# MLP phase: placing the closing second-bias add of the last token group on the Vector engine instead of GPSIMD

A Trainium2 kernel in raw Bass, reviewed for correctness before it was run.

## The reference

~~~python
import numpy as np
import jax
import jax.numpy as jnp
def _softmax(x, axis=-1):
    return jax.nn.softmax(x, axis=axis)
def _gelu(x):
    return jax.nn.gelu(x, approximate=True)
def _silu(x):
    return jax.nn.silu(x)
def _sigmoid(x):
    return jax.nn.sigmoid(x)
def _layernorm(x, axis=-1, eps=1e-05):
    m = jnp.mean(x, axis=axis, keepdims=True)
    v = jnp.var(x, axis=axis, keepdims=True)
    return (x - m) / jnp.sqrt(v + eps)
def _scatter_add(tgt, idx, src, axis=0):
    return tgt.at[idx].add(src)
def _segment_sum(src, seg, n):
    return jax.ops.segment_sum(src, seg, n)
kernel_name = 'mk_recurrent_d1_jaxref_r8_f1a464'
def setup_inputs(seed: int=0):
    np.random.seed(seed)
    _w = jnp.asarray
    def _L0_attn_setup():
        import jax, jax.numpy as jnp
        import numpy as np
        HIDDEN = 256
        HEADS = 16
        HEAD_DIM = HIDDEN // HEADS
        NEG = -10000000000.0
        key = jax.random.key(seed)
        k1, k2, k3 = jax.random.split(key, 3)
        x = jax.random.normal(k1, (2, 256, HIDDEN), dtype=jnp.float32)
        w_qkv = jax.random.normal(k2, (HIDDEN, 3 * HIDDEN), dtype=jnp.float32) / np.sqrt(HIDDEN)
        w_out = jax.random.normal(k3, (HIDDEN, HIDDEN), dtype=jnp.float32) / np.sqrt(HIDDEN)
        return {'x': x, 'w_qkv': w_qkv, 'w_out': w_out}
    _L0_attn_in = _L0_attn_setup()
    def _L0_ffn_setup():
        import jax, jax.numpy as jnp
        import numpy as np
        N_BLOCKS = 6
        DIM = 256
        HIDDEN = 4 * DIM
        LN_EPS = 1e-05
        W_SCALE = 0.02
        def _block(x, w1, b1, w2, b2):
            h = jax.nn.gelu(jnp.einsum('bsd,hd->bsh', x, w1) + b1, approximate=False)
            return jnp.einsum('bsh,dh->bsd', h, w2) + b2 + x
        def _layernorm(x, g, b):
            mu = jnp.mean(x, axis=-1, keepdims=True)
            var = jnp.mean(jnp.square(x - mu), axis=-1, keepdims=True)
            return (x - mu) * jax.lax.rsqrt(var + LN_EPS) * g + b
        key = jax.random.key(seed)
        ks = jax.random.split(key, 4)
        x = jax.random.normal(ks[0], (4, 256, DIM), dtype=jnp.float32)
        W1 = jax.random.normal(ks[1], (N_BLOCKS, HIDDEN, DIM), dtype=jnp.float32) * W_SCALE
        B1 = jnp.zeros((N_BLOCKS, HIDDEN), dtype=jnp.float32)
        W2 = jax.random.normal(ks[2], (N_BLOCKS, DIM, HIDDEN), dtype=jnp.float32) * W_SCALE
        B2 = jnp.zeros((N_BLOCKS, DIM), dtype=jnp.float32)
        LN_G = jnp.ones((N_BLOCKS - 1, DIM), dtype=jnp.float32)
        LN_B = jnp.zeros((N_BLOCKS - 1, DIM), dtype=jnp.float32)
        return {'x': x, 'W1': W1, 'B1': B1, 'W2': W2, 'B2': B2, 'LN_G': LN_G, 'LN_B': LN_B}
    _L0_ffn_in = _L0_ffn_setup()
    _d = {'L0_attn_x': _L0_attn_in['x'], 'L0_attn_w_qkv': _L0_attn_in['w_qkv'], 'L0_attn_w_out': _L0_attn_in['w_out'], 'L0_ffn_W1': _L0_ffn_in['W1'], 'L0_ffn_B1': _L0_ffn_in['B1'], 'L0_ffn_W2': _L0_ffn_in['W2'], 'L0_ffn_B2': _L0_ffn_in['B2'], 'L0_ffn_LN_G': _L0_ffn_in['LN_G'], 'L0_ffn_LN_B': _L0_ffn_in['LN_B']}
    _x0 = _d['L0_attn_x']
    _d['L0_attn_x'] = jax.random.normal(jax.random.fold_in(jax.random.key(seed), 1), (4, 1024, 256), dtype=_x0.dtype)
    del _x0
    return _d
def reference(L0_attn_x, L0_attn_w_qkv, L0_attn_w_out, L0_ffn_W1, L0_ffn_B1, L0_ffn_W2, L0_ffn_B2, L0_ffn_LN_G, L0_ffn_LN_B):
    def _L0_attn_ref(x, w_qkv, w_out):
        import jax, jax.numpy as jnp
        import numpy as np
        HIDDEN = 256
        HEADS = 16
        HEAD_DIM = HIDDEN // HEADS
        NEG = -10000000000.0
        b, s, _ = x.shape
        qkv = x @ w_qkv
        qkv = qkv.reshape(b, s, 3, HEADS, HEAD_DIM)
        q, k, v = (qkv[:, :, 0], qkv[:, :, 1], qkv[:, :, 2])
        scale = jnp.sqrt(jnp.float32(HEAD_DIM)).astype(x.dtype)
        q = q / scale
        scores = jnp.einsum('bqhd,bkhd->bhqk', q, k)
        causal_mask = jnp.arange(s)[:, None] >= jnp.arange(s)[None, :]
        scores = jnp.where(causal_mask[None, None], scores, NEG)
        attn = jax.nn.softmax(scores, axis=-1)
        out = jnp.einsum('bhqk,bkhd->bqhd', attn, v).reshape(b, s, HIDDEN)
        return out @ w_out
    def _L0_ffn_ref(x, W1, B1, W2, B2, LN_G, LN_B):
        import jax, jax.numpy as jnp
        import numpy as np
        N_BLOCKS = 6
        DIM = 256
        HIDDEN = 4 * DIM
        LN_EPS = 1e-05
        W_SCALE = 0.02
        def _block(x, w1, b1, w2, b2):
            h = jax.nn.gelu(jnp.einsum('bsd,hd->bsh', x, w1) + b1, approximate=False)
            return jnp.einsum('bsh,dh->bsd', h, w2) + b2 + x
        def _layernorm(x, g, b):
            mu = jnp.mean(x, axis=-1, keepdims=True)
            var = jnp.mean(jnp.square(x - mu), axis=-1, keepdims=True)
            return (x - mu) * jax.lax.rsqrt(var + LN_EPS) * g + b
        for i in range(N_BLOCKS):
            x = _block(x, W1[i], B1[i], W2[i], B2[i])
            if i < N_BLOCKS - 1:
                x = _layernorm(x, LN_G[i], LN_B[i])
        return x
    x = L0_attn_x
    xn = _layernorm(x, axis=-1)
    s = _L0_attn_ref(xn, L0_attn_w_qkv, L0_attn_w_out)
    g = _silu(_L0_ffn_ref(xn, L0_ffn_W1, L0_ffn_B1, L0_ffn_W2, L0_ffn_B2, L0_ffn_LN_G, L0_ffn_LN_B))
    x = x + s * g
    return x
_drawn_inputs = setup_inputs
def setup_inputs(seed=0):
    import zlib
    import numpy as np
    out = dict(_drawn_inputs(seed))
    spreads = {'L0_ffn_B1': (0.0, 0.8),
     'L0_ffn_B2': (0.0, 0.363),
     'L0_ffn_LN_G': (1.0, 0.568),
     'L0_ffn_LN_B': (0.0, 0.443)}
    factors = {}
    for name, (base, spread) in spreads.items():
        noise = np.random.default_rng([zlib.crc32(name.encode()), seed]).standard_normal(out[name].shape)
        drawn = base * np.exp(spread * noise) if base else spread * noise
        out[name] = jnp.asarray(drawn.astype(out[name].dtype))
    for name, factor in factors.items():
        out[name] = (out[name] * factor).astype(out[name].dtype)
    return out
~~~

## The kernel before

This version passed the check below.

Parts that the change does not touch are left out, as marked.

~~~python
from contextlib import ExitStack
import concourse.bass as bass
from concourse import mybir
F32 = mybir.dt.float32
F32R = mybir.dt.float32r
BF16 = mybir.dt.bfloat16
ALU = mybir.AluOpType
ACT = mybir.ActivationFunctionType
AX_X = mybir.AxisListType.X
P = 128
BATCH, SEQ, DIM = 4, 1024, 256
TOK = BATCH * SEQ
HEADS, HD = 16, 16
HALVES = DIM // P
GT = 512
TILES = GT // P
GROUPS = TOK // GT
PAIRS = GROUPS // 2
BLOCKS = 6
HID = 4 * DIM
CH = HID // P
EPS = 1e-5
HG = 4
QT = SEQ // P
BANK = 512
PARTS = 3
STACK = 6 * HD
ROWS = STACK + PARTS
EARLY = 10
TURN = 6
DVE_COLUMN, DVE_START = 2.5, 150
ACT_COLUMN, ACT_START = 2.0, 500
TO_OTHER, TO_TENSOR = 600, 380
LOADS = 12
OUT_DMAS = HG
OT = 4
NEG = -1.0e30
class Bufs:
    def __init__(self, nc, ctx):
        self.nc, self.ctx = nc, ctx
    def sb(self, name, shape, dt=F32):
        return self.ctx.enter_context(self.nc.sbuf_tensor(name, shape, dt))
    def ps(self, name, shape, dt=F32):
        return self.ctx.enter_context(self.nc.psum_tensor(name, shape, dt))
    def sem(self, name):
        return self.ctx.enter_context(self.nc.semaphore(name))
# ... lines 47 to 80 left out
def project(nc, x, wqkv, scratch, keep):
    qd, kd, vd = scratch["q"], scratch["k"], scratch["v"]
    xth, xtl, xres, y, ident = keep["xth"], keep["xtl"], keep["xres"], keep["y"], keep["ident"]
    with ExitStack() as ctx:
# ... lines 85 to 194 left out
        def _(dve):
# ... lines 196 to 198 left out
            def statistics(g, u, n):
# ... lines 200 to 207 left out
                dve.wait_ge(mean_done, g + 1)
                nc.vector.tensor_scalar(var[u][:], mv[u][:, :, 1], EPS, None, ALU.add).then_inc(var_ready, 1)
            def norm(g, u, n):
                dve.wait_ge(transposed, g + 1)
# ... lines 212 to 307 left out
            pe.wait_ge(ident_ready, 2)
            def transpose(g, u):
                pe.wait_ge(normed, g + 3)
                pe.wait_ge(low_done, g + 1)
                for c in range(HALVES):
                    for j in range(TILES):
                        i = nc.tensor.transpose(tr_ps[:, c, j * P:(j + 1) * P], y[u][:, j, c * P:(c + 1) * P], ident[:])
                i.then_inc(transposed, 1)
            transpose(0, 0)
            pe.wait_ge(w_split, 1)
            def body(p, last):
                for u in range(2):
                    g = 2 * p + u
                    pe.wait_ge(low_done, g + 2)
                    for m in range(4):
                        if m == 2 and not (last and u == 1):
                            transpose(g + 1, 1 - u)
                        pe.wait_ge(rest_done, 4 * g + m + 1)
                        cols = slice(P * m, P * m + P)
                        for c in range(HALVES):
                            for w, t in ((wh, gth), (wh, gtl), (wl, gth)):
                                i = nc.tensor.matmul(qk_ps[m][:], w[:, c, cols], t[u][:, c, :],
                                                     start=(c == 0 and w is wh and t is gth),
                                                     stop=(c == HALVES - 1 and w is wl))
                        i.then_inc(qk_done, 1)
                    pe.wait_ge(v_copied, g + 1)
                    for j in range(TILES):
                        for c in range(HALVES):
                            for t, w in ((gth, wh), (gth, wl), (gtl, wh)):
                                first = c == 0 and t is gth and w is wh
                                i = nc.tensor.matmul(v_ps[:, j, :], t[u][:, c, j * P:(j + 1) * P],
                                                     w[:, c, 2 * DIM:3 * DIM], start=(first and j % 2 == 0),
                                                     stop=(c == HALVES - 1 and t is gtl), skip_group_check=True)
                    i.then_inc(v_done, 1)
            pairs(pe, body)
def mlp(nc, w1t, w2t, b1, b2, ln_g, ln_b, scratch, keep):
    fd = scratch["f"]
    xth, xtl, xres, y, ident = keep["xth"], keep["xtl"], keep["xres"], keep["y"], keep["ident"]
    SLOTS = BLOCKS * GROUPS
    with ExitStack() as ctx:
        b = Bufs(nc, ctx)
        raw1 = [b.sb(f"m_raw1{u}", [P, HALVES, P]) for u in range(2)]
        raw2 = [b.sb(f"m_raw2{u}", [P, DIM]) for u in range(2)]
        w1h = [keep["shared"][0][:].rearrange("p (c n) -> p c n", c=HALVES), b.sb("m_w1h1", [P, HALVES, HID], F32R)]
        w1l = [keep["shared"][1][:].rearrange("p (c n) -> p c n", c=HALVES), b.sb("m_w1l1", [P, HALVES, HID], F32R)]
        w2h = [keep["shared"][2][:].rearrange("p (c n) -> p c n", c=CH), b.sb("m_w2h1", [P, CH, DIM], F32R)]
        w2l = [keep["shared"][3][:].rearrange("p (c n) -> p c n", c=CH), b.sb("m_w2l1", [P, CH, DIM], F32R)]
        b1s = [b.sb(f"m_b1s{u}", [P, CH]) for u in range(2)]
        b2s = [b.sb(f"m_b2s{u}", [P, 1, DIM]) for u in range(2)]
        lng = [b.sb(f"m_lng{u}", [P, DIM]) for u in range(2)]
        lnb = [b.sb(f"m_lnb{u}", [P, DIM]) for u in range(2)]
        hid = [b.sb(f"m_hid{k}", [P, GT]) for k in range(2)]
        hidh = [b.sb(f"m_hidh{k}", [P, GT], F32R) for k in range(4)]
        hidl = [b.sb(f"m_hidl{k}", [P, GT], F32R) for k in range(4)]
        stats = b.sb("m_stats", [P, TILES, 6])
        mv = b.sb("m_mv", [P, TILES, 2])
        var = b.sb("m_var", [P, TILES])
        rstd = b.sb("m_rstd", [P, TILES])
        h_ps = [b.ps(f"m_h_ps{k}", [P, GT]) for k in range(2)]
        y_ps = [b.ps(f"m_y_ps{u}", [P, TILES, DIM]) for u in range(2)]
        tr_ps = b.ps("m_tr_ps", [P, HALVES, GT])
        raw_loaded = [b.sem(f"m_raw_loaded{u}") for u in range(2)]
        bias_loaded = [b.sem(f"m_bias_loaded{u}") for u in range(2)]
        ln_loaded = [b.sem(f"m_ln_loaded{u}") for u in range(2)]
        w_high, w_split = b.sem("m_w_high"), b.sem("m_w_split")
        w1_done, gelu_done, low_done = b.sem("m_w1_done"), b.sem("m_gelu_done"), b.sem("m_low_done")
        w2_done, y_added, b2_added = b.sem("m_w2_done"), b.sem("m_y_added"), b.sem("m_b2_added")
        stats_done, mean_done, var_ready = b.sem("m_stats_done"), b.sem("m_mean_done"), b.sem("m_var_ready")
        rstd_ready, scaled, x_ready = b.sem("m_rstd_ready"), b.sem("m_scaled"), b.sem("m_x_ready")
        transposed, xth_done, xtl_done = b.sem("m_transposed"), b.sem("m_xth_done"), b.sem("m_xtl_done")
        xres_done, passed = b.sem("m_xres_done"), b.sem("m_passed")
        f_stored = [b.sem(f"m_f_stored{u}") for u in range(2)]
        stacks_loaded, piece_done, piece_maxed = b.sem("m_stacks_loaded"), b.sem("m_piece_done"), b.sem("m_piece_maxed")
        stacks = shared_stacks(keep)
        PIECES = max_pieces()
        block = ctx.enter_context(nc.Block())
        class Slot:
            def __init__(s, i, gp, u, par, nth, kind, first, searching=False):
                s.i, s.gp, s.u, s.par, s.nth, s.kind = i, gp, u, par, nth, kind
                s.g = 2 * gp + u
                s.t = GROUPS * i + s.g
                s.seam = first and u == 0
                s.start = kind == "first" and s.seam
                s.second = kind == "first" and first and u == 1
                s.epar = 1 - par if s.seam else par
                s.enth = nth - (1 - par) if s.seam else nth
                s.eg = GROUPS - 1 if s.seam else s.g - 1
                s.first = first
                s.final = kind == "last" and not s.seam
                s.more = kind != "last"
                s.searching = searching
                s.turning = not s.start and not s.second and (s.more or first)
                s.tg = GROUPS - 2 + u if first else s.g - 2
            def pieces(s, k, later):
                if not s.searching:
                    return range(0)
                step, steps = 2 * (CH * s.u + k) + later, 4 * CH
                return range(len(PIECES) * step // steps, len(PIECES) * (step + 1) // steps)
        def sweep(eng, slot, begin=None):
            def one(i, par, nth, kind):
                if begin:
                    begin(i, par, nth, kind)
                for u in range(2):
                    slot(Slot(i, 0, u, par, nth, kind, True))
                searching = kind == "last"
                with eng.Fori(1, PAIRS - 1 if searching else PAIRS) as gp:
                    for u in range(2):
                        slot(Slot(i, gp, u, par, nth, kind, False))
                if searching:
                    for u in range(2):
                        slot(Slot(i, PAIRS - 1, u, par, nth, kind, False, True))
            one(0, 0, 1, "first")
            with eng.Fori(0, (BLOCKS - 2) // 2) as q:
                one(2 * q + 1, 1, q + 1, "middle")
                one(2 * q + 2, 0, q + 2, "middle")
            one(BLOCKS - 1, 1, BLOCKS // 2, "last")
        @block.sync
        def _(sp):
            w1v = w1t.rearrange("i (c p) h -> i p c h", p=P)
            def load_raw(i, g, u):
                sp.dma_start(raw1[u][:], w1v[i][:, :, bass.ds(P * g, P)]).then_inc(raw_loaded[u], 16)
                sp.dma_start(raw2[u][:], w2t[i, bass.ds(P * g, P), :]).then_inc(raw_loaded[u], 16)
            def load_bias(i, par):
                sp.dma_start(b1s[par][:], b1[i]).then_inc(bias_loaded[par], 16)
                sp.dma_start(b2s[par][:, 0, :], b2[bass.ds(i, 1), :].broadcast_to([P, DIM])).then_inc(bias_loaded[par], 16)
            for g in range(GROUPS):
                if g >= 2:
                    sp.wait_ge(w_split, g - 1)
                load_raw(0, g, g % 2)
                if g == 0:
                    load_bias(0, 0)
            def begin(i, par, nth, kind):
                if kind == "last":
                    return
                if kind == "middle":
                    sp.wait_ge(x_ready, GROUPS * i - 7)
                sp.dma_start(lng[par][:], ln_g[bass.ds(i, 1), :].broadcast_to([P, DIM])).then_inc(ln_loaded[par], 16)
                sp.dma_start(lnb[par][:], ln_b[bass.ds(i, 1), :].broadcast_to([P, DIM])).then_inc(ln_loaded[par], 16)
            def slot(s):
                if s.more:
                    piece = GROUPS * (s.i + 1) + s.g
                    sp.wait_ge(w_split, piece - 1)
                    load_raw(s.i + 1, s.g, s.u)
                    if s.second or (s.kind == "middle" and s.first and s.u == 1):
                        if s.kind == "middle":
                            sp.wait_ge(b2_added, GROUPS * s.i)
                        load_bias(s.i + 1, 1 - s.par)
                if s.kind == "last" and s.first and s.u == 1:
                    sp.wait_ge(w2_done, CH * GROUPS * (BLOCKS - 1) + 4)
                    for hg in range(2):
                        load_stacks(sp, scratch, *stacks[hg], 0, hg, stacks_loaded)
                if s.final:
                    store_f(s.t, s.eg, s.epar, (s.u + 1) % 2)
            def store_f(t, eg, epar, yu):
                sp.wait_ge(b2_added, t)
                sp.dma_start(fd.rearrange("(g j p) d -> g p j d", p=P, j=TILES)[eg], y[yu][:]).then_inc(f_stored[yu], 16)
            sweep(sp, slot, begin)
            store_f(SLOTS, GROUPS - 1, 1, 1)
            for u in range(2):
                sp.wait_ge(f_stored[u], 16 * (PAIRS + 1))
        @block.gpsimd
        def _(pool):
            def slot(s):
                if not s.start:
                    add_b2(s.t, s.epar, 1 - s.u)
                    if not s.final:
                        pool.wait_ge(var_ready, s.t)
                        nc.gpsimd.tensor_tensor(rstd[:], var[:], keep["mhalf"][:], ALU.pow).then_inc(rstd_ready, 1)
            def add_b2(t, epar, yu):
                pool.wait_ge(y_added, t + 2)
                nc.gpsimd.tensor_tensor(y[yu][:], y[yu][:], b2s[epar][:].broadcast_to([P, TILES, DIM]),
                                        ALU.add).then_inc(b2_added, 1)
            def begin(i, par, nth, kind):
                pool.wait_ge(bias_loaded[par], 32 * nth)
            sweep(pool, slot, begin)
            add_b2(SLOTS, 1, 1)
        @block.scalar
        def _(act):
            act.preload_act_table(ACT.Gelu)
            act.sem_inc(gelu_done, 2)
            act.sem_inc(xres_done, 1)
            for u in range(2):
                act.sem_inc(f_stored[u], 16)
            def begin(i, par, nth, kind):
                act.wait_ge(bias_loaded[par], 32 * nth)
            def slot(s):
                for k in range(CH):
                    n = CH * s.t + k
                    act.wait_ge(w1_done, n + 1)
                    act.wait_ge(low_done, n + 1)
                    nc.scalar.activation(hid[k % 2][:], h_ps[k % 2][:], ACT.Gelu, bias=b1s[s.par][:, k:k + 1])
                    act.wait_ge(w2_done, n + 1)
                    nc.scalar.activation(hidh[k % 4][:], h_ps[k % 2][:], ACT.Gelu, bias=b1s[s.par][:, k:k + 1]).then_inc(gelu_done, 1)
                    if k == 1 and s.turning:
                        act.wait_ge(transposed, s.t)
                        nc.scalar.activation(xth[:, :, bass.ds(GT * s.tg, GT)], tr_ps[:], ACT.Copy).then_inc(xth_done, 1)
                if s.start or s.final:
                    return
                act.wait_ge(x_ready, s.t + 1)
                nc.scalar.activation(xres[:, bass.ds(TILES * s.eg, TILES), :], y[1 - s.u][:], ACT.Copy).then_inc(xres_done, 1)
            sweep(act, slot, begin)
        @block.vector
        def _(dve):
            dve.sem_inc(low_done, 2)
            dve.sem_inc(y_added, 2)
            dve.sem_inc(xtl_done, 1)
            dve.sem_inc(x_ready, 1)
            def split_weights(i, g, u, par, nth):
                piece = GROUPS * i + g
                cols = bass.ds(P * g, P)
                dve.wait_ge(raw_loaded[u], 32 * nth)
                nc.vector.tensor_copy(w1h[par][:, :, cols], raw1[u][:])
                nc.vector.tensor_copy(w2h[par][:, bass.ds(g, 1), :].squeeze(1), raw2[u][:]).then_inc(w_high, 1)
                dve.wait_ge(w_high, piece + 1)
                nc.vector.tensor_tensor(w1l[par][:, :, cols], raw1[u][:], w1h[par][:, :, cols].bitcast(F32), ALU.subtract)
                nc.vector.tensor_tensor(w2l[par][:, bass.ds(g, 1), :].squeeze(1), raw2[u][:], w2h[par][:, bass.ds(g, 1), :].squeeze(1).bitcast(F32),
                                        ALU.subtract).then_inc(w_split, 1)
            for g in range(2):
                split_weights(0, g, g % 2, 0, 1)
            def add_y(t, eg, yu):
                dve.wait_ge(w2_done, CH * t + 4)
                nc.vector.tensor_tensor(y[yu][:], y_ps[yu][:], xres[:, bass.ds(TILES * eg, TILES), :],
                                        ALU.add).then_inc(y_added, 1)
            def piece_max(p):
                dve.wait_ge(piece_done, p + 1)
                row_max(nc, keep["mx"][0], by_head(tr_ps[:, p % 2, :], PIECES[p]), PIECES[p]).then_inc(piece_maxed, 1)
            def slot(s):
                epilogue = not (s.start or s.final)
                if not s.start:
                    if s.kind == "last" and not s.first:
                        dve.wait_ge(f_stored[1 - s.u], 16 * s.gp + 16 * s.u)
                        dve.wait_ge(transposed, GROUPS * (BLOCKS - 1) + 1)
                        dve.wait_ge(xres_done, GROUPS * (BLOCKS - 1) + 1)
                    elif not s.second:
                        dve.wait_ge(transposed, s.t - 1)
                        dve.wait_ge(xres_done, s.t - 1)
                    add_y(s.t, s.eg, 1 - s.u)
                yy = y[1 - s.u]
                for k in range(CH):
                    n = CH * s.t + k
                    for p in s.pieces(k, False):
                        piece_max(p)
                    dve.wait_ge(gelu_done, n + 3)
                    nc.vector.tensor_tensor(hidl[k % 4][:], hid[k % 2][:], hidh[k % 4][:].bitcast(F32),
                                            ALU.subtract).then_inc(low_done, 1)
                    for p in s.pieces(k, True):
                        piece_max(p)
                    if k == 1 and epilogue:
                        dve.wait_ge(b2_added, s.t)
                        for j in range(TILES):
                            i = nc.vector.bn_stats(stats[:, j, :], yy[:, j, :])
                        i.then_inc(stats_done, 1)
                    if k == 2 and s.turning:
                        cols = bass.ds(GT * s.tg, GT)
                        dve.wait_ge(xth_done, s.t - 1)
                        nc.vector.tensor_tensor(xtl[:, :, cols], tr_ps[:], xth[:, :, cols].bitcast(F32),
                                                ALU.subtract).then_inc(xtl_done, 1)
                    if k == 2 and epilogue:
                        wait_apart(dve, stats_done, s.t, passed)
                        for j in range(TILES):
                            i = nc.vector.bn_aggr(mv[:, j, :], stats[:, j, :])
                        i.then_inc(mean_done, 1)
                    if k == 3 and epilogue:
                        dve.wait_ge(mean_done, s.t)
                        nc.vector.tensor_scalar(var[:], mv[:, :, 1], EPS, None, ALU.add).then_inc(var_ready, 1)
                        dve.wait_ge(ln_loaded[s.epar], 32 * s.enth)
                        for j in range(TILES):
                            i = nc.vector.scalar_tensor_tensor(yy[:, j, :], yy[:, j, :], mv[:, j, 0:1], lng[s.epar][:],
                                                               ALU.subtract, ALU.mult)
                        i.then_inc(scaled, 1)
                    if s.start and k < GROUPS - 2:
                        split_weights(0, k + 2, k % 2, 0, k // 2 + 2)
                    if k == (7 if s.start else 4) and s.more:
                        split_weights(s.i + 1, s.g, s.u, 1 - s.par, 4 * (s.i + 1) + s.gp + 1)
                    if k == 5 and epilogue:
                        dve.wait_ge(scaled, s.t)
                        dve.wait_ge(rstd_ready, s.t)
                        for j in range(TILES):
                            i = nc.vector.scalar_tensor_tensor(yy[:, j, :], yy[:, j, :], rstd[:, j:j + 1], lnb[s.epar][:],
                                                               ALU.mult, ALU.add)
                        i.then_inc(x_ready, 1)
            sweep(dve, slot)
            dve.wait_ge(f_stored[1], 16 * PAIRS)
            add_y(SLOTS, GROUPS - 1, 1)
        @block.tensor
        def _(pe):
            pe.sem_inc(w2_done, 4)
            pe.sem_inc(transposed, 1)
            def begin(i, par, nth, kind):
                if kind != "first":
                    pe.wait_ge(w_split, GROUPS * (i + 1))
            def slot(s):
                tokens = bass.ds(GT * s.g, GT)
                def up(k):
                    if s.start:
                        pe.wait_ge(w_split, k + 1)
                    pe.wait_ge(gelu_done, CH * s.t + k + 1)
                    for c in range(HALVES):
                        for w, x in ((w1h, xth), (w1h, xtl), (w1l, xth)):
                            i = nc.tensor.matmul(h_ps[k % 2][:], w[s.par][:, c, k * P:(k + 1) * P], x[:, c, tokens],
                                                 start=(c == 0 and w is w1h and x is xth), stop=(c == HALVES - 1 and w is w1l))
                    i.then_inc(w1_done, 1)
                def down(k):
                    pe.wait_ge(low_done, CH * s.t + k + 3)
                    if k == 0:
                        pe.wait_ge(y_added, s.t + 1)
                    for j in range(TILES):
                        for h, w in ((hidh, w2h), (hidh, w2l), (hidl, w2h)):
                            i = nc.tensor.matmul(y_ps[s.u][:, j, :], h[k % 4][:, j * P:(j + 1) * P], w[s.par][:, k, :],
                                                 start=(k == 0 and j % 2 == 0 and h is hidh and w is w2h),
                                                 stop=(k == CH - 1 and h is hidl), skip_group_check=True)
                    i.then_inc(w2_done, 1)
                def piece(p):
                    if p == 0:
                        pe.wait_ge(stacks_loaded, 2 * LOADS * 16)
                        pe.wait_ge(xtl_done, GROUPS * (BLOCKS - 1) + 1)
                    if p >= 2:
                        pe.wait_ge(piece_maxed, p - 1)
                    to = by_head(tr_ps[:, p % 2, :], PIECES[p])
                    piece_products(nc, to, *stacks[0], PIECES[p], keep).then_inc(piece_done, 1)
                if s.kind != "first":
                    pe.wait_ge(xtl_done, s.t - 6)
                def turn():
                    pe.wait_ge(x_ready, s.t)
                    pe.wait_ge(xtl_done, s.t - 1)
                    for c in range(HALVES):
                        for j in range(TILES):
                            i = nc.tensor.transpose(tr_ps[:, c, j * P:(j + 1) * P],
                                                    y[s.u][:, j, c * P:(c + 1) * P], ident[:])
                    i.then_inc(transposed, 1)
                for k in range(CH):
                    up(k)
                    if k == 1 and s.turning:
                        turn()
                    for p in s.pieces(k, False):
                        piece(p)
                    if k >= 2:
                        down(k - 2)
                    for p in s.pieces(k, True):
                        piece(p)
                down(CH - 2)
                down(CH - 1)
            sweep(pe, slot, begin)
def attention_steps():
    return [(half, kt, max(P * kt, BANK * half), BANK * (half + 1)) for half in range(2) for kt in range(HG * (half + 1))]
def score_units():
    units = []
    for step, (_, _, lo, hi) in enumerate(attention_steps()):
        heads = 2 if hi - lo > BANK // 2 else HG
        units += [(step, j, heads) for j in range(0, HG, heads)]
    return units
def attend(nc, x, wout, scratch, keep):
    vd, od = scratch["v"], scratch["o"]
    identb, mx = keep["identb"], keep["mx"]
    N_GROUPS = BATCH * HG
    PIECES = max_pieces()
    NP = len(PIECES)
    UNITS = score_units()
    NU = len(UNITS)
    CHAIN = 5
    STEPS = attention_steps()
    NS = len(STEPS)
    LAST_OF = [max(n for n, unit in enumerate(UNITS) if unit[0] == step) for step in range(NS)]
    FIRST_OF = [min(n for n, unit in enumerate(UNITS) if unit[0] == step) for step in range(NS)]
    LATE = 3
    DUE = [unit + LATE for unit in LAST_OF]
    BUFS = 3
    BANKS = 3
    with ExitStack() as ctx:
        b = Bufs(nc, ctx)
        qs = [stack[0] for stack in shared_stacks(keep)] + [b.sb(f"a_qs{s}", [P, HG, SEQ], BF16) for s in range(2, HG)]
        ks = [stack[1] for stack in shared_stacks(keep)] + [b.sb(f"a_ks{s}", [P, HG, SEQ], BF16) for s in range(2, HG)]
        v_raw = [b.sb(f"a_v_raw{u}", [P, QT, HG * HD]) for u in range(2)]
        va = [b.sb(f"a_va{u}", [P, QT, HG, 2 * HD]) for u in range(2)]
        prob = [b.sb(f"a_prob{u}", [P, HG, BANK]) for u in range(BUFS)]
        oout = [b.sb(f"a_oout{u}", [P, SEQ]) for u in range(2)]
        rest = b.sb("a_rest", [P, HG * QT])
        nm = b.sb("a_nm", [P, PARTS, HG * QT], BF16)
        ones = b.sb("a_ones", [PARTS, 1, SEQ], BF16)
        nmt = b.sb("a_nmt", [PARTS * HG * QT, P], BF16)
        st_ps = [b.ps(f"a_st_ps{u}", [P, SEQ]) for u in range(2)]
        s_ps = [b.ps(f"a_s_ps{u}", [P, BANK]) for u in range(BANKS)]
        o_ps = b.ps("a_o_ps", [P, BANK])
        qk_loaded = [b.sem(f"a_qk_loaded{s}") for s in range(HG)]
        v_loaded = [b.sem(f"a_v_loaded{u}") for u in range(2)]
        ones_ready, v_ones, v_ready = b.sem("a_ones_ready"), b.sem("a_v_ones"), b.sem("a_v_ready")
        k_ones = b.sem("a_k_ones")
        piece_done, piece_maxed = b.sem("a_piece_done"), b.sem("a_piece_maxed")
        m_chain, nm_ready, nmt_done, nmt_ready, nm_stored = b.sem("a_m_chain"), b.sem("a_nm_ready"), b.sem("a_nmt_done"), b.sem("a_nmt_ready"), b.sem("a_nm_stored")
        st_done, exp_done, masked, av_done = b.sem("a_st_done"), b.sem("a_exp_done"), b.sem("a_masked"), b.sem("a_av_done")
        o_copied, pool_passed, sp_passed = b.sem("a_o_copied"), b.sem("a_pool_passed"), b.sem("a_sp_passed")
        o_stored = [b.sem(f"a_o_stored{u}") for u in range(2)]
        block = ctx.enter_context(nc.Block())
        def unit_ps(unit):
            step, _, heads = UNITS[unit]
            _, _, lo, hi = STEPS[step]
            pitch = BANK if heads == 2 else hi - lo
            return st_ps[unit % 2][:, 0:heads * pitch].rearrange("p (h n) -> p h n", n=pitch)[:, :, 0:hi - lo]
        assert (NP + 1) % BANKS == 0
        def piece_ps(p):
            return by_head(s_ps[(p + (p >= TURN)) % BANKS], PIECES[p])
        turned = s_ps[TURN % BANKS][:].bitcast(BF16)[0:PARTS * HG * QT, 0:P]
        def groups(eng, body):
            for hg in range(HG):
                body(0, hg, hg > 0, 2)
            with eng.Fori(1, BATCH - 1) as bt:
                for hg in range(HG):
                    body(bt, hg, True, 2)
            for hg in range(HG):
                body(BATCH - 1, hg, True, min(2, HG - 1 - hg))
        @block.sync
        def _(sp):
            def load_values(bt, hg):
                seq = bass.ds(SEQ * bt, SEQ)
                vr = vd[seq, HG * HD * hg:HG * HD * (hg + 1)].rearrange("(t p) d -> p t d", p=P)
                sp.dma_start(v_raw[hg % 2][:], vr).then_inc(v_loaded[hg % 2], 16)
            def store_max(n, slot):
                sp.wait_ge(nmt_ready, n + 2)
                for part in range(PARTS):
                    src = nmt[part * HG * QT:(part + 1) * HG * QT, :]
                    dst = qs[slot][STACK + part:STACK + part + 1, :, :].rearrange("a h (t q) -> a (h t) q", q=P)
                    sp.dma_start(dst, src).then_inc(nm_stored, 16)
            def store_o(n, bt, hg):
                wait_apart(sp, o_copied, 2 * n + 3, sp_passed)
                for j in range(HG):
                    sp.dma_start(od[hg, j, :, bass.ds(SEQ * bt, SEQ)],
                                 oout[hg % 2][2 * HD * j:2 * HD * j + HD + 1, :]).then_inc(o_stored[hg % 2], 16)
            for hg in range(2):
                sp.sem_inc(qk_loaded[hg], LOADS * 16)
                load_values(0, hg)
            store_max(0, 0)
            def load_rows(n):
                tokens = bass.ds(TOK // N_GROUPS * n, TOK // N_GROUPS)
                tiles = bass.ds(QT // HG * n, QT // HG)
                for to, rows in (("x", x), ("f", scratch["f"])):
                    sp.dma_start(keep[to][:, tiles, :], rows[tokens, :].rearrange("(t p) d -> p t d", p=P)).then_inc(keep["rows_loaded"], 16)
            def body(bt, hg, before, follow):
                n = HG * bt + hg
                if follow == 2:
                    if before:
                        wait_apart(sp, av_done, NS * n - 4, sp_passed)
                    wait_apart(sp, v_ready, n + 1, sp_passed)
                    load_stacks(sp, scratch, qs[(hg + 2) % HG], ks[(hg + 2) % HG], bt + (hg + 2) // HG, (hg + 2) % HG,
                                qk_loaded[(hg + 2) % HG])
                    load_values(bt + (hg + 2) // HG, (hg + 2) % HG)
                if before:
                    store_o(n - 1, *((bt, hg - 1) if hg else (bt - 1, HG - 1)))
                load_rows(n)
                if follow:
                    store_max(n + 1, (hg + 1) % HG)
            groups(sp, body)
            for u in range(2):
                sp.wait_ge(o_stored[u], 16 * OUT_DMAS * (1 + HG // 2))
            sp.dma_start(keep["wo"][:], wout.rearrange("(c p) n -> p c n", p=P)).then_inc(keep["wo_loaded"], 16)
            for c in range(OT):
                load_pair(sp, od, keep, 2 * c, c)
            store_o(N_GROUPS - 1, BATCH - 1, HG - 1)
            sp.wait_ge(keep["rows_loaded"], 2 * 16 * N_GROUPS)
            for u in range(2):
                sp.wait_ge(o_stored[u], 16 * OUT_DMAS * (N_GROUPS // 2 + 1))
# ... lines 768 to 791 left out
        def _(act):
            act.preload_act_table(ACT.Exp)
            act.wait_ge(ones_ready, 1)
            for s in range(HG):
                act.dma_start(ks[s][STACK:ROWS, :, :], ones[:].broadcast_to([PARTS, HG, SEQ])).then_inc(k_ones, 16)
            act.sem_inc(exp_done, 2)
            act.sem_inc(o_copied, 1)
# ... lines 799 to 967 left out
def combine(nc, out, scratch, keep):
    od, ident = scratch["o"], keep["ident"]
    N = TOK // P
    S = 2 * OT
    R = HD + 1
    with ExitStack() as ctx:
# ... lines 974 to 1023 left out
        def _(pool):
            pool.sem_inc(added, S)
            def body(k, i, s, nth):
                pool.wait_ge(mixed, i + S + 1)
                c, t = s // 2, s % 2
                nc.gpsimd.tensor_tensor(res[c][:, t, :], res[c][:, t, :],
                                        keep["x"][:, bass.ds(i, 1), :].squeeze(1), ALU.add).then_inc(added, 1)
            steps(pool, (0,), body)
        @block.scalar
# ... lines 1033 to 1046 left out
        def _(dve):
# ... lines 1048 to 1054 left out
            def body(k, i, s, nth):
                if k == 0:
                    dve.wait_ge(heads_done, i + 1)
                    nc.vector.reciprocal(inv[s][:], t_ps[s % 2][:, :, HD:HD + 1]).then_inc(inv_done, 1)
                    dve.wait_ge(inv_done, i + 1)
                    nc.vector.tensor_tensor(on[s][:], t_ps[s % 2][:, :, 0:HD], inv[s][:].broadcast_to([P, HEADS, HD]),
                                            ALU.mult).then_inc(divided, 1)
                elif k == 1:
# ... lines 1063 to 1098 left out
def gated_block(nc, x, wqkv, wout, w1t, b1, w2t, b2, ln_g, ln_b, out):
    scratch = {
        "q": nc.dram_tensor("q_parts", [DIM, PARTS, TOK], BF16, kind="Internal").ap(),
        "k": nc.dram_tensor("k_parts", [DIM, PARTS, TOK], BF16, kind="Internal").ap(),
        "v": nc.dram_tensor("values", [TOK, DIM], F32, kind="Internal").ap(),
        "f": nc.dram_tensor("mlp_out", [TOK, DIM], F32, kind="Internal").ap(),
        "o": nc.dram_tensor("attention_t", [HG, HG, HD + 1, TOK], F32, kind="Internal").ap(),
# ... lines 1106 to 1133 left out
def kernel(L0_attn_x, L0_attn_w_qkv, L0_attn_w_out, L0_ffn_W1, L0_ffn_B1, L0_ffn_W2, L0_ffn_B2, L0_ffn_LN_G, L0_ffn_LN_B):
# ... lines 1135 to 1138 left out
    arrays = {
# ... lines 1140 to 1142 left out
        "w1t": np.asarray(L0_ffn_W1).transpose(0, 2, 1),
        "b1": np.asarray(L0_ffn_B1).reshape(BLOCKS, CH, P).transpose(0, 2, 1),
        "w2t": np.asarray(L0_ffn_W2).transpose(0, 2, 1),
        "b2": np.asarray(L0_ffn_B2),
# ... lines 1147 to 1150 left out
    args = [nc.dram_tensor(k, v.shape, mybir.dt.from_np(v.dtype), kind="ExternalInput").ap() for k, v in arrays.items()]
    out = nc.dram_tensor("out", [TOK, DIM], F32, kind="ExternalOutput").ap()
# ... lines 1153 to 1156 left out
~~~

## The change

After the last MLP slot, one group's output still needs its residual add, its second bias and its store. The residual add already runs on the Vector engine, so the change issues the bias add there too, directly behind it. This drops a GPSIMD handoff and a slower GPSIMD elementwise pass from the tail of the phase. The Vector engine waits for the last block's bias load and for its own residual add, then raises `b2_added` so that the store on the sync queue proceeds as before.

~~~diff
--- before.py
+++ after.py
@@ -479,9 +479,8 @@
                                         ALU.add).then_inc(b2_added, 1)
             def begin(i, par, nth, kind):
                 pool.wait_ge(bias_loaded[par], 32 * nth)
             sweep(pool, slot, begin)
-            add_b2(SLOTS, 1, 1)
         @block.scalar
         def _(act):
             act.preload_act_table(ACT.Gelu)
             act.sem_inc(gelu_done, 2)
@@ -588,8 +587,11 @@
                         i.then_inc(x_ready, 1)
             sweep(dve, slot)
             dve.wait_ge(f_stored[1], 16 * PAIRS)
             add_y(SLOTS, GROUPS - 1, 1)
+            dve.wait_ge(bias_loaded[1], 32 * (BLOCKS // 2))
+            dve.wait_ge(y_added, SLOTS + 2)
+            nc.vector.tensor_tensor(y[1][:], y[1][:], b2s[1][:].broadcast_to([P, TILES, DIM]), ALU.add).then_inc(b2_added, 1)
         @block.tensor
         def _(pe):
             pe.sem_inc(w2_done, 4)
             pe.sem_inc(transposed, 1)
~~~

## The check

The check is the build for the chip, then a run in the instruction-level simulator with its race detector on. The run must end, and the outputs must be finite and agree with the reference within bounds. The ways it can end:

A. it passes
B. a data race: two accesses to the same memory (SBUF, PSUM or DRAM) that nothing orders, a PSUM bank conflict among them
C. a semaphore race: a wait that different increments can meet, or an increment or clear that is not ordered with a wait and can change what the wait sees
D. deadlock or hang: instructions wait on each other for ever, whether the build finds the cycle, the simulator stops, or the run times out
E. NaN or inf turns up in an output or on the way
F. wrong values: finite, but they differ from the reference by more than the check allows
G. a read of memory that was never written or still holds another tile's data, or an access out of bounds
H. the build refuses the kernel: no space, an operand or instruction that the hardware rules do not allow, or a check of the builder such as low-precision accumulation
I. the chip stops the program with an error

## The review, before the run

The constants are GROUPS = 8, PAIRS = 4, BLOCKS = 6, SLOTS = 48 and CH = 8.

**Order of increments on `b2_added` (least trusted).** Before the change only GPSIMD raised this semaphore, so the value n meant that its first n adds were done. Now GPSIMD raises it for t = 1..47 and the Vector engine raises it once more. The total is still 48, so the last wait, `store_f(SLOTS, GROUPS - 1, 1, 1)`, needs every increment and is sound.

The wait before it is the doubtful one. In slot 47 (g = 7, u = 1) sync runs `store_f(s.t, s.eg, s.epar, (s.u + 1) % 2)`, which waits for `b2_added` >= 47 and stores y[0]. That value should mean GPSIMD's 47th add, on y[0]. It can also be reached by 46 GPSIMD increments plus the Vector one, unless the Vector increment is ordered after GPSIMD's 47th.

The waits that precede the Vector increment include these:
- `dve.wait_ge(f_stored[1], 16 * PAIRS)` needs 64. The Scalar engine seeds 16, and the stores at g = 2, 4 and 6 add 48. The last of them is slot 46's, issued after `b2_added` >= 46. It proves 46, not 47.
- At the start of slot 47 the Vector engine waits for `f_stored[0]` >= 16*3 + 16 = 64. That covers the store of slot 45.
- `w2_done` >= 8*48 + 4 comes from TensorE. In slot 47 TensorE waits on `gelu_done`, `low_done`, `y_added`, `xtl_done` and the piece semaphores. None of these depends on GPSIMD's add 47.
- The Scalar engine returns early in final slots and never waits on `b2_added` there.
- `bias_loaded[1]` comes from sync's loads, and `y_added` comes from the Vector engine itself.
- The epilogue's `dve.wait_ge(b2_added, s.t)` is skipped, because `epilogue` is false in final slots.

So nothing orders GPSIMD's increment 47 before the Vector increment. Two engines raise one counter with an intermediate wait between them, and that wait can be met by either. In time GPSIMD has almost a whole slot of slack, so the stored values would normally be right. The semaphore still does not establish the order. If the early case occurred, the DMA would read y[0] while GPSIMD was writing it.

**y[1].** Its previous GPSIMD add is t = 46 and its previous reader is that slot's store. Both are covered by `f_stored[1]` >= 64. The residual add writes y[1] and raises `y_added` to 2 + 48 = 50, and `dve.wait_ge(y_added, SLOTS + 2)` waits for 50. The same-engine read after write is therefore guarded.

**b2s[1].** Blocks 1, 3 and 5 each load `b1s[1]` and `b2s[1]` with two DMAs of 16 each, so the total is 96. The wait is 32 * 3 = 96. No later load overwrites it. Safe.

**Final store.** Sync waits for `b2_added` >= 48, and `f_stored[1]` ends at 80 = 16*(PAIRS+1). Safe.

**Deadlock.** GPSIMD's sweep no longer has a tail, and its 47 adds need `y_added` up to 49, which the Vector engine supplies in the sweep. No cycle appears.

**PSUM.** The new instruction touches only SBUF. `y_ps[1]` is read by the unchanged `add_y`.

**Operands and numerics.** The shapes are [P, TILES, DIM] with a step-0 broadcast of [P, 1, DIM], all fp32, as they were on GPSIMD. Both SBUF inputs start at partition 0, so the quadrant hazard for two-input Vector instructions does not arise. Updating in place with identical patterns is fine, and the arithmetic is the same fp32 add.

A separate semaphore for the Vector add, or a `dve.wait_ge(b2_added, SLOTS - 1)` before it, would close the gap. Neither is present.

Chances: A 0.21, B 0.07, C 0.66, D 0.02, E 0.005, F 0.015, G 0.01, H 0.01, I 0.00.

Forecast: C.

## The result

The version failed with a semaphore race.

~~~text
SemaphoreRace: DVE (I-4268) increments semaphore 147:m_b2_added from 47 to 48 and is not ordered after SP (I-1436)'s wait for it >= 47, which can be met by Pool (I-1607) (incremented it to 47) and also by this update: on hardware the wait may pass after either.
~~~

## The repair

A later version passed the same check. Against the failing version:

~~~diff
--- before.py
+++ after.py
@@ -369,19 +369,19 @@
         raw_loaded = [b.sem(f"m_raw_loaded{u}") for u in range(2)]
         bias_loaded = [b.sem(f"m_bias_loaded{u}") for u in range(2)]
         ln_loaded = [b.sem(f"m_ln_loaded{u}") for u in range(2)]
         w_high, w_split = b.sem("m_w_high"), b.sem("m_w_split")
         w1_done, gelu_done, low_done = b.sem("m_w1_done"), b.sem("m_gelu_done"), b.sem("m_low_done")
         w2_done, y_added, b2_added = b.sem("m_w2_done"), b.sem("m_y_added"), b.sem("m_b2_added")
         stats_done, mean_done, var_ready = b.sem("m_stats_done"), b.sem("m_mean_done"), b.sem("m_var_ready")
         rstd_ready, scaled, x_ready = b.sem("m_rstd_ready"), b.sem("m_scaled"), b.sem("m_x_ready")
         transposed, xth_done, xtl_done = b.sem("m_transposed"), b.sem("m_xth_done"), b.sem("m_xtl_done")
-        xres_done, passed = b.sem("m_xres_done"), b.sem("m_passed")
+        xres_done, passed, last_added = b.sem("m_xres_done"), b.sem("m_passed"), b.sem("m_last_added")
         f_stored = [b.sem(f"m_f_stored{u}") for u in range(2)]
         stacks_loaded, piece_done, piece_maxed = b.sem("m_stacks_loaded"), b.sem("m_piece_done"), b.sem("m_piece_maxed")
         stacks = shared_stacks(keep)
         PIECES = max_pieces()
         block = ctx.enter_context(nc.Block())
         class Slot:
             def __init__(s, i, gp, u, par, nth, kind, first, searching=False):
                 s.i, s.gp, s.u, s.par, s.nth, s.kind = i, gp, u, par, nth, kind
                 s.g = 2 * gp + u
@@ -451,24 +451,24 @@
                     if s.second or (s.kind == "middle" and s.first and s.u == 1):
                         if s.kind == "middle":
                             sp.wait_ge(b2_added, GROUPS * s.i)
                         load_bias(s.i + 1, 1 - s.par)
                 if s.kind == "last" and s.first and s.u == 1:
                     sp.wait_ge(w2_done, CH * GROUPS * (BLOCKS - 1) + 4)
                     for hg in range(2):
                         load_stacks(sp, scratch, *stacks[hg], 0, hg, stacks_loaded)
                 if s.final:
-                    store_f(s.t, s.eg, s.epar, (s.u + 1) % 2)
-            def store_f(t, eg, epar, yu):
-                sp.wait_ge(b2_added, t)
+                    store_f(b2_added, s.t, s.eg, (s.u + 1) % 2)
+            def store_f(added, count, eg, yu):
+                sp.wait_ge(added, count)
                 sp.dma_start(fd.rearrange("(g j p) d -> g p j d", p=P, j=TILES)[eg], y[yu][:]).then_inc(f_stored[yu], 16)
             sweep(sp, slot, begin)
-            store_f(SLOTS, GROUPS - 1, 1, 1)
+            store_f(last_added, 1, GROUPS - 1, 1)
             for u in range(2):
                 sp.wait_ge(f_stored[u], 16 * (PAIRS + 1))
         @block.gpsimd
         def _(pool):
             def slot(s):
                 if not s.start:
                     add_b2(s.t, s.epar, 1 - s.u)
                     if not s.final:
                         pool.wait_ge(var_ready, s.t)
@@ -584,19 +584,19 @@
                         for j in range(TILES):
                             i = nc.vector.scalar_tensor_tensor(yy[:, j, :], yy[:, j, :], rstd[:, j:j + 1], lnb[s.epar][:],
                                                                ALU.mult, ALU.add)
                         i.then_inc(x_ready, 1)
             sweep(dve, slot)
             dve.wait_ge(f_stored[1], 16 * PAIRS)
             add_y(SLOTS, GROUPS - 1, 1)
             dve.wait_ge(bias_loaded[1], 32 * (BLOCKS // 2))
             dve.wait_ge(y_added, SLOTS + 2)
-            nc.vector.tensor_tensor(y[1][:], y[1][:], b2s[1][:].broadcast_to([P, TILES, DIM]), ALU.add).then_inc(b2_added, 1)
+            nc.vector.tensor_tensor(y[1][:], y[1][:], b2s[1][:].broadcast_to([P, TILES, DIM]), ALU.add).then_inc(last_added, 1)
         @block.tensor
         def _(pe):
             pe.sem_inc(w2_done, 4)
             pe.sem_inc(transposed, 1)
             def begin(i, par, nth, kind):
                 if kind != "first":
                     pe.wait_ge(w_split, GROUPS * (i + 1))
             def slot(s):
                 tokens = bass.ds(GT * s.g, GT)
~~~

## Which parts matter

Each of these was run through the same check:

- only the part of the repair at lines 378 to 378 (from `xres_done, passed = b.sem("m_xres_done"), b.sem("m_passed")`) of the failing version: failed with a semaphore race, as before
- the repair without its part at lines 460 to 465 (from `store_f(s.t, s.eg, s.epar, (s.u + 1) % 2)`) of the failing version: deadlocked ("DeadlockException: Deadlock detected! / simulate(): machine quiescent with 5 timeline(s) still parked — deadlock: /   core 0 I-1438: parked on SemWait { wait: SyncWait { sync_type: semaphore, id: 147, ant_name: Some("m_b2_added"), wait_mode: sem_ge_imm, wait_value: Some(48), wait_reg: None }, receive_overhead_ns: 0 }")
- the repair without its part at lines 593 to 593 (from `nc.vector.tensor_tensor(y[1][:], y[1][:], b2s[1][:].broadcast_to([P, T`) of the failing version: failed with a semaphore race, as before

## Why

**The fault.** The new last line of the Vector program ends in `.then_inc(b2_added, 1)`. GPSIMD's `add_b2` already raises the same counter, once for every slot but the first. Before the change GPSIMD was its only incrementer, so a value of n meant that its first n adds were done.

**The count.**
- GPSIMD adds for t = 1 to 47, and the Vector engine supplies number 48.
- Sync waits inside the sweep through `store_f(s.t, s.eg, s.epar, (s.u + 1) % 2)`. The last slot has i = 5 and g = 7, so s.t = 8*5 + 7 = 47 and the buffer is y[0].
- No other sync wait on `b2_added` asks for 47. The other `store_f` calls ask for 41 to 46 and for 48, and the wait written out in `slot` asks for `GROUPS * s.i`. The reported wait for >= 47 is therefore this one.
- With GPSIMD at 46, either GPSIMD's 47th add or the Vector add would bring the counter to 47.

**What fails to order them.** The Vector increment follows `dve.wait_ge(f_stored[1], 16 * PAIRS)`, a wait for 64. The Scalar engine seeds 16, and the y[1] stores at g = 2, 4 and 6 give 48. The last of these is slot 46's, which comes before the wait for 47 in sync's program. It shows that sync passed 46 and nothing later.

In slot 47 the Vector engine waits for `f_stored[0]` >= 16*3 + 16 = 64, which reaches only slot 45's store. The `w2_done`, `y_added` and `bias_loaded` waits do not pass through GPSIMD's 47th add or through sync's wait for 47. `epilogue` is false in a final slot, so the Vector engine's own wait on `b2_added` is skipped there.

In the simulated run the order was the good one: GPSIMD made 47 and the Vector engine moved it "from 47 to 48". The checker objects because nothing orders the Vector increment after sync's wait for 47.

**The repair.** A new semaphore `last_added` carries the Vector add, and the last store waits for it with `store_f(last_added, 1, GROUPS - 1, 1)`. `b2_added` has one incrementer again and ends at 47, so the wait for 47 can be met only by GPSIMD's 47th add. This is a cure: each wait again names one event.

The last store does not lose cover by dropping the wait for 48. GPSIMD's last add to y[1] (t = 46) precedes slot 46's store, which `f_stored[1]` >= 64 covers. Slot 47's store keeps its own wait for 47.

**What the runs of parts decide.**
- The declaration alone leaves the race, since nothing uses the new semaphore.
- Without the `store_f` part, sync stands after its sweep at the wait for `b2_added` >= 48. GPSIMD's sweep ends at 47 and the Vector engine now raises `last_added`, so no increment is left to come. The tool shows the wait for 48 parked.
- Without the change to the Vector line the race returns as before. By the code, the last store would then also wait for a `last_added` that nobody raises, but the race is what was reported.

The Vector increment and the store's wait must therefore move together. Dropping `epar`, which `store_f` never used, is tidying. It was not run on its own.

**Not settled.** No run kept a shared counter and added ordering. Making the Vector engine wait for `f_stored[0]` >= 16 * (PAIRS + 1) before its increment would, by the code, put it after sync's wait for 47, at the cost of waiting for that store (not run).

## On a chip

It could do harm: if GPSIMD's 47th add ran later than the Vector engine's closing add, sync could store y[0] before or during its bias add, and group 6 of `mlp_out` could be wrong with no error from the semaphore. The code gives GPSIMD almost a whole slot of slack and the simulated run came out in the good order, so it would probably be rare. This rests on the code and the tool message; no chip timing is shown.

## The review in hindsight

The review was right, and it picked the same wait and the same two incrementers as the tool. The deciding step was the count on `f_stored[1]`: "It proves 46, not 47." It then went through other waits before the Vector increment and found none that passes through GPSIMD's 47th add. Noting that the total of 48 is sound while an intermediate value is ambiguous kept it from stopping at the balanced count.

One statement goes further than the evidence. The review says that a separate semaphore, "or a `dve.wait_ge(b2_added, SLOTS - 1)` before it, would close the gap." The runs support the separate semaphore. The extra wait would order GPSIMD's 47th increment before the Vector one, which is enough for the data. The message, however, complains that the Vector increment "is not ordered after SP (I-1436)'s wait", and the extra wait does not put it after that wait. Whether the checker would accept it was not run.

## What to carry to other kernels

When one operation moves to another engine, look at the semaphore it raises. If the old engine still raises that semaphore, check every intermediate wait on it as well as the final total. For each intermediate wait, find the line that forces the new engine's increment to come after it, or after every increment it counts, and count which trip that line really proves. Where no line does, nor orders it after the increments that the wait counts, one cure is to give the moved operation its own semaphore: change its increment and every wait that needs it together, and check what else the old wait covered: here, changing the increment alone deadlocked and leaving it on the old counter raced.
